# A change to a kernel

A Trainium2 kernel in raw Bass. Each change is traced through the code before it is run; then its result is given, and at the end why.

## The inputs

The reference program's inputs, by name, type and shape:

~~~text
x: float32 [64, 128, 256]
adj: int32 [64, 128, 128]
L0_gnn_ln1_g: float32 [256]
L0_gnn_ln1_b: float32 [256]
L0_gnn_ln2_g: float32 [256]
L0_gnn_ln2_b: float32 [256]
L0_gnn_wq: float32 [256, 256]
L0_gnn_bq: float32 [256]
L0_gnn_wk: float32 [256, 256]
L0_gnn_bk: float32 [256]
L0_gnn_wv: float32 [256, 256]
L0_gnn_bv: float32 [256]
L0_gnn_wo: float32 [256, 256]
L0_gnn_bo: float32 [256]
L0_gnn_w1: float32 [256, 1024]
L0_gnn_b1: float32 [1024]
L0_gnn_w2: float32 [1024, 256]
L0_gnn_b2: float32 [256]
L1_gnn_Wq: float32 [256, 256]
L1_gnn_Wk: float32 [256, 256]
L1_gnn_Wv: float32 [256, 256]
L1_gnn_Wo: float32 [256, 256]
L1_gnn_bo: float32 [256]
L1_gnn_gamma: float32 [256]
L1_gnn_beta: float32 [256]
~~~

## The kernel

This version passes the check below. Parts that the changes do not touch are left out, as marked.

~~~python
import concourse.bass as bass
from concourse import mybir
from contextlib import ExitStack
GRAPHS, NODES, D = 64, 128, 256
HEADS = 8
HD = D // HEADS
HIDDEN = 4 * D
PER = 4
GROUPS = GRAPHS // PER + 1
TOK = PER * NODES
KT = D // 128
HT = HIDDEN // 128
HPT = 128 // HD
# ... lines 14 to 22 left out
    return 2 if isinstance(g, int) and g in (0, GROUPS - 1) else PER
# ... lines 24 to 27 left out
def pair0(g):
    return 0 if isinstance(g, int) and g == 0 else 2 * g - 1
def ln0(g):
    return 0 if isinstance(g, int) and g == 0 else 13 * g - 6
def ln_end(g):
    return ln0(g) + 3 * size(g) + 1
# ... lines 34 to 39 left out
def build(nc, x, adj, ln1_g, ln1_b, ln2_g, ln2_b, wq, bq, wk, bk, wv, bv, wo, bo, w1, b1, w2, b2,
# ... lines 41 to 49 left out
    with ExitStack() as ctx:
# ... lines 51 to 72 left out
        minus_half = sb("minus_half", [128, PER])
        probe = sb("probe", [128, 1])
# ... lines 75 to 140 left out
        bank = [ctx.enter_context(nc.psum_tensor(f"bank{i}", [128, 512], f32)) for i in range(8)]
# ... lines 142 to 180 left out
        pe_s, pe_pT, pe_av, pe_wo = sem("pe_s"), sem("pe_pT"), sem("pe_av"), sem("pe_wo")
# ... lines 182 to 187 left out
        act_k, act_q, act_v = sem("act_k"), sem("act_q"), sem("act_v")
# ... lines 189 to 193 left out
        act_t, act_vo = sem("act_t"), sem("act_vo")
        act_p1, act_p1T = sem("act_p1"), sem("act_p1T")
        ln_dve = {n: sem(f"ln{n}_dve") for n in (1, 2, 3)}
# ... lines 197 to 206 left out
        dve_t, dve_vo = sem("dve_t"), sem("dve_vo")
# ... lines 208 to 223 left out
        def _(sp):
            def load_x(g):
                if not (isinstance(g, int) and g <= 1):
                    sp.wait_ge(ln_dve[1], ln0(g))
# ... lines 228 to 237 left out
            def store_blocks(g, q):
                sp.wait_ge(dve_blocks, blocks_done(g, q, HPT - 1))
# ... lines 240 to 276 left out
            def turn(gp, gc):
# ... lines 278 to 301 left out
        def _(pe):
# ... lines 303 to 340 left out
            def shifts_up(part):
                if part == 0:
                    pe.wait_ge(w_load["w1"], 32)
                    pe.wait_ge(act_v, 1)
# ... lines 345 to 363 left out
            def l1_product(k, m):
# ... lines 365 to 367 left out
                else:
                    pe.wait_ge(dve_l1, 1)
                    pe.wait_ge(act_v, 3)
# ... lines 371 to 376 left out
            def norm_transpose(g):
                if isinstance(g, int) and g == 2:
                    pe.wait_ge(dve_l1, 1)
                pe.wait_ge(ln_dve[1], ln_end(g))
# ... lines 381 to 386 left out
            def project_k(g, m):
                if isinstance(g, int) and g <= 2:
# ... lines 389 to 391 left out
                    if g == 2 and m == 1:
                        pe.wait_ge(act_v, pair0(g) + 1)
# ... lines 394 to 399 left out
            def project_q(g, m):
# ... lines 401 to 409 left out
            def project_v(g, q):
# ... lines 411 to 416 left out
                elif not (isinstance(g, int) and g < 3):
                    pe.wait_ge(*((dve_x1, pair0(g) - 1), (dve_vo, g - 2))[q])
# ... lines 419 to 423 left out
            def scores(g, q):
# ... lines 425 to 450 left out
            def attend(g, q):
                if by_blocks(g):
                    pe.wait_ge(park_load[q], 16 * g - 16)
                    if not is_last(g):
                        pe.wait_ge(dve_h, HT * g - HT + 7 + q)
# ... lines 456 to 458 left out
                pe.wait_ge(act_v, pair0(g) + q + 1)
# ... lines 460 to 465 left out
            def out_project(g, q):
                if isinstance(g, int) and g == 0:
                    pe.wait_ge(dve_wo, 1)
                pe.wait_ge(dve_attn, pair0(g) + q + 1)
                for b in range(2):
                    for t in range(KT):
                        last = mm3(bank[at("wo", g)[q]][:, row(b)], both(avT_of[q], ALL, 2 * b + t), both(wo_p, ALL, t),
                                   t == 0, t == KT - 1)
                last.then_inc(pe_wo, 1)
            def n2_transpose(g, B):
# ... lines 476 to 479 left out
                pe.wait_ge(ln_dve[2], ln_end(g))
# ... lines 481 to 484 left out
            def mlp_up(g, j, A):
                if j == 0:
                    pe.wait_ge(dve_n2T, 2 * g + 2)
                if is_last(g):
                    if j >= 4:
                        pe.wait_ge(dve_h, HT * g + j - 3)
                elif isinstance(g, int) and g == 0:
                    if j == 4:
                        pe.wait_ge(act_v, 2)
                    elif j == 6:
                        pe.wait_ge(dve_lo, SPLIT["qk1"])
                elif j == 2:
                    pe.wait_ge(dve_y, graph0(g) - 2 if not isinstance(g, int) or g > 1 else graph0(g))
                elif j == 3:
                    pe.wait_ge(dve_y, graph0(g))
                    if isinstance(g, int) and g == 1:
                        pe.wait_ge(act_v, pair0(g + 2))
                elif j >= 4:
                    pe.wait_ge(dve_h, HT * g + j - 3)
# ... lines 504 to 507 left out
            def mlp_down(g, q, graphs=(0, 1)):
                if q == 0 and graphs[0] == 0:
                    pe.wait_ge(dve_h, HT * g + (7 if isinstance(g, int) and g == 0 else 5))
                for b in [2 * q + i for i in graphs]:
                    for i in range(HT):
                        j = hidden(g, i)
                        if b == 0:
                            pe.wait_ge(dve_h, HT * g + i + 1)
# ... lines 516 to 519 left out
            def last_down(g, b, tiles):
                if b == 0 and tiles[0] == 0:
                    pe.wait_ge(dve_h, HT * g + 5)
                for j in tiles:
                    if b == 0:
                        pe.wait_ge(dve_h, HT * g + j + 1)
# ... lines 526 to 529 left out
            def x2_transpose(g):
                pe.wait_ge(dve_x2, pair0(g) + (size(g) if is_last(g) else size(g) // 2))
                if isinstance(g, int) and g == 0:
                    pe.wait_ge(dve_lo, SPLIT["vo1"])
                for t in range(KT):
                    for b in range(size(g)):
                        last = tr(bank[at("x2", g)[t]][:, nodes(b)], home("x2", g)[:, b, 128 * t:128 * t + 128], ident[:, :])
                    last.then_inc(pe_x2T, 1)
            def t_project(g):
# ... lines 539 to 547 left out
            def scores1(g):
                pe.wait_ge(act_t, g + 1)
                pe.wait_ge(dve_t, g + 1)
                for b in range(size(g)):
                    for t in range(KT):
                        last = mm(bank[at("s1", g)][:, nodes(b)], home("tT", g)[:, t, nodes(b)], home("x2T_f", g)[:, t, nodes(b)],
                                  start=(t == 0), stop=(t == KT - 1))
                last.then_inc(pe_s1, 1)
            def vo_project(g, q, P):
                if isinstance(g, int) and g == 0:
                    pe.wait_ge(dve_lo, SPLIT["vo1"])
                if P and q == 0:
                    pe.wait_ge(act_v, pair0(g + 2) + 1)
# ... lines 561 to 567 left out
            def p1_transpose(g):
                if isinstance(g, int) and g == GROUPS - 2:
                    pe.wait_ge(dve_vo, g)
                elif not (is_last(g) or isinstance(g, int) and g == 0):
                    pe.wait_ge(act_vo, g + 1)
                for b in range(size(g)):
                    pe.wait_ge(act_p1, graph0(g) + b + 1)
                    last = tr(bank[at("p1", g)][:, nodes(b)], home("p1", g)[:, b, :], ident[:, :])
                last.then_inc(pe_p1T, 1)
            def attend1(g, q):
# ... lines 578 to 585 left out
            def attend1_pairs(g):
                pe.wait_ge(act_vo, g + 1)
                if size(g) > 2:
                    pe.wait_ge(dve_vo, g)
                for q in pairs(g):
                    attend1(g, q)
            def turn(gp, ga, gb):
# ... lines 593 to 619 left out
                if size(gp) > 2:
                    project_v(gp, 1)
                pe.wait_ge(act_vo, gb + 1)
                attend1(gb, 0)
                pe.wait_ge(dve_vo, gb)
                if size(gp) > 2:
                    pe.wait_ge(act_v, pair0(gp) + 2)
                attend1(gb, 1)
            def first_turn():
                pe.wait_ge(dve_lo, SPLIT["w1"])
                for j in range(6):
                    mlp_up(0, j, True)
                p_transpose(1, 0)
                mlp_up(0, 6, True)
                attend(1, 0)
                mlp_up(0, 7, True)
                out_project(1, 0)
                pe.wait_ge(dve_x1, 2)
                scores(1, 1)
                l1_transpose(2)
                project_v(1, 1)
                pe.wait_ge(dve_lo, SPLIT["w2"])
                mlp_down(0, 0)
                norm_transpose(2)
# ... lines 644 to 646 left out
                project_v(2, 0)
                x2_transpose(0)
                project_k(2, 0)
                p_transpose(1, 1)
                project_k(2, 1)
                attend(1, 1)
                project_q(2, 0)
                out_project(1, 1)
                project_q(2, 1)
                t_project(0)
                scores(2, 0)
                pe.wait_ge(act_q, 6)
                scores1(0)
# ... lines 660 to 668 stand in the diff
                mlp_up(gb, 4, True)
                attend(ga, 0)
                mlp_up(gb, 5, True)
                mlp_up(gb, 6, True)
                out_project(ga, 0)
                mlp_up(gb, 7, True)
                mlp_down(gb, 0)
                n2_transpose(ga, False)
                mlp_down(gb, 1)
                for j in range(4):
                    mlp_up(ga, j, False)
                x2_transpose(gb)
                for j in range(4, HT):
                    mlp_up(ga, j, False)
                t_project(gb)
                vo_project(gb, 0, False)
                scores1(gb)
                last_down(ga, 0, range(0, HT))
                last_down(ga, 1, range(0, 2))
                p1_transpose(gb)
                last_down(ga, 1, range(2, HT))
                pe.wait_ge(dve_vo, gb)
                attend1(gb, 0)
                x2_transpose(ga)
                vo_project(gb, 1, False)
                t_project(ga)
                pe.wait_ge(act_vo, gb + 1)
                attend1(gb, 1)
                scores1(ga)
                vo_project(ga, 0, False)
                p1_transpose(ga)
                pe.wait_ge(act_vo, ga + 1)
                attend1(ga, 0)
# ... lines 702 to 705 left out
            norm_transpose(0)
# ... lines 707 to 709 left out
            project_k(0, 0)
            project_k(0, 1)
            pe.wait_ge(dve_lo, SPLIT["wq"])
            project_q(0, 0)
            project_q(0, 1)
            scores(0, 0)
            shift_v()
            pe.wait_ge(dve_lo, SPLIT["wv"])
            project_v(0, 0)
            shift_bo()
            norm_transpose(1)
            shifts_up(0)
            project_k(1, 0)
            project_k(1, 1)
            l1_transpose(0)
            p_transpose(0, 0)
            shifts_up(1)
            attend(0, 0)
            project_q(1, 0)
            out_project(0, 0)
            project_q(1, 1)
            l1_transpose(1)
            shifts_up(2)
            scores(1, 0)
            n2_transpose(0, False)
            l1_product(0, 0)
# ... lines 736 to 742 stand in the diff
            last_turn(GROUPS - 1, GROUPS - 2)
        @block.scalar
        def _(act):
            run = nc.scalar.activation
            for n, src, k in vectors[:4]:
                act.dma_start(vec_rows[first_col[n]:first_col[n] + k, :], src.rearrange("(t p) -> t p", p=128)).then_inc(vec_load, 16)
            def identity(dst, src, **kw):
                return run(dst, src, ACT.Identity, **kw)
            def high(n, w, gain=None):
                act.wait_ge(w_load[n], 16)
                for t in range(KT):
                    last = run(w[0][:, t, :], raw[n][:, t, :], ACT.Copy, scale=gain[:, t:t + 1])
                last.then_inc(act_hi, 1)
            def high_w1():
                act.wait_ge(w_load["w1"], 32)
                for t in range(KT):
                    last = run(w1_p[0][:, t, :], w1_raw[t], ACT.Copy, scale=cols["ln2_g"][:, t:t + 1])
                last.then_inc(act_hi, 1)
            def high_w2():
                act.wait_ge(w_load["w2"], 32)
                for i in range(2):
                    last = run(w2_p[0][:, 4 * i:4 * i + 4, :], w2_raw[i], ACT.Copy)
                last.then_inc(act_hi, 1)
            def layer1_high(k):
                w, scale = ((qk1_p, SCALE1), (vo1_p, 1.0))[k]
                act.wait_ge(pe_l1_mm, 1 + k)
                run(w[0][:, :, :], bank[l1_mm_bank[k]][:, :].rearrange("p (m d) -> p m d", m=KT), ACT.Copy,
                    scale=scale).then_inc(act_hi, 1)
            def l1_copy(i, n):
                act.wait_ge(pe_l1, 1 + i)
                run(l1_T[n], bank[l1_bank[i]][:, :].rearrange("p (c d) -> p c d", c=KT), ACT.Identity).then_inc(act_l1, 1)
            def nxT_copy(g):
                for t in range(KT):
                    act.wait_ge(pe_nxT, 2 * g + t + 1)
                    identity(nxT[0][:, t, toks(g)], bank[at("nx", g)[t]][:, toks(g)]).then_inc(act_nxT, 1)
            def k_copy(g, t):
                act.wait_ge(pe_k, 2 * g + t + 1)
                if t == 0:
                    act.wait_ge(pe_s, pair0(g))
                    if isinstance(g, int) and g == 1:
                        act.wait_ge(dve_wo, 1)
                run(kT[:, t, toks(g)], bank[at("k", g)[t]][:, toks(g)], ACT.Identity, bias=cols["bk"][:, t:t + 1]).then_inc(act_k, 1)
            def q_copy(g, t):
                act.wait_ge(pe_q, 2 * g + t + 1)
                run(qT[:, t, toks(g)], bank[at("q", g)[t]][:, toks(g)], ACT.Identity, bias=cols["bq"][:, t:t + 1]).then_inc(act_q, 1)
            def v_copy(g, q):
                act.wait_ge(pe_v, pair0(g) + q + 1)
                act.wait_ge(pe_av, pair0(g) - 1 if q == 0 and not (isinstance(g, int) and g < 2) else pair0(g))
                identity(v[:, of_pair(q), :, :],
                         bank[at("v", g)[q]][:, :].rearrange("p (b h d) -> p b h d", b=2, h=HEADS)).then_inc(act_v, 1)
            def exps(g, q, r):
# ... lines 794 to 799 left out
                for place in range(4):
                    scored, part = bank[r][:, NODES * place:NODES * place + NODES], p_s[:, r, place, :]
                    to, of = (part, scored) if by_blocks(g) else (scored, part)
                    last = run(to, of, ACT.Exp, scale=-1.0,
                               bias=neg_max[:, r, place:place + 1], accum_out=psum[:, r, place:place + 1])
                last.then_inc(act_p, 1)
            def pT_copy(g, q, r):
                act.wait_ge(pe_pT, 4 * (pair0(g) + q) + r + 1)
                run(pT_of[q][:, r, :, :], bank[r][:, :].rearrange("p (h n) -> p h n", h=4), ACT.Identity).then_inc(act_pT, 1)
            def high_wo():
                act.wait_ge(w_load["wo"], 16)
                run(wo_p[0][:, :, :], raw["wo"], ACT.Copy).then_inc(act_wo, 1)
            def attn_high(g, q):
                act.wait_ge(pe_av, pair0(g) + q + 1)
                act.wait_ge(pe_wo, pair0(g))
                identity(avT_of[q][0], bank[at("av", g)[q]][:, :].rearrange("p (h n) -> p h n", h=4)).then_inc(act_attn, 1)
            def n2T_copy(g):
                for t in range(KT):
                    act.wait_ge(pe_n2T, 2 * g + t + 1)
                    identity(n2T[0][:, t, toks(g)], bank[at("n2", g)[t]][:, toks(g)]).then_inc(act_n2T, 1)
            def gelu(g, i):
# ... lines 821 to 825 left out
                else:
                    act.wait_ge(pe_up, HT * g + j + 1)
                h = up_place(g, j)
                run(h, h, ACT.Gelu, bias=cols["b1"][:, j:j + 1]).then_inc(act_h, 1)
                act.wait_ge(act_h, HT * g + i + 1)
                act.wait_ge(pe_down, pair0(g))
                identity(hT[0][:, j, toks(g)], h).then_inc(act_h_hi, 1)
            def x2T_copy(g, tiles=range(KT)):
                for t in tiles:
                    act.wait_ge(pe_x2T, 2 * g + t + 1)
                    identity(home("x2T_f", g)[:, t, toks(g)], bank[at("x2", g)[t]][:, toks(g)]).then_inc(act_x2T, 1)
            def x2T_high(g, tiles=range(KT)):
                for t in tiles:
                    act.wait_ge(act_x2T, 2 * g + t + 1)
                    identity(home("x2T", g)[0][:, t, toks(g)], home("x2T_f", g)[:, t, toks(g)]).then_inc(act_x2T_hi, 1)
# ... lines 841 to 847 left out
            def t_copy(g):
                act.wait_ge(pe_t, 2 * g + 1)
                run(home("tT", g)[:, 0, toks(g)], bank[at("t", g)[0]][:, toks(g)], ACT.Identity).then_inc(act_t, 1)
            def exps1(g):
                act.wait_ge(dve_s1, g + 1)
                act.wait_ge(dve_r1, g)
                for b in range(size(g)):
                    p = home("p1", g)[:, b, :]
                    run(p, p, ACT.Exp, scale=-1.0, bias=neg_max1[:, b:b + 1],
                        accum_out=sum1[:, b:b + 1]).then_inc(act_p1, 1)
            def vo_copy(g, q=0):
                act.wait_ge(pe_vo, pair0(g) + q + 1)
                run(home("vo", g)[:, of_pair(q), :], bank[at("vo", g)[q]][:, :].rearrange("p (b d) -> p b d", b=2), ACT.Identity).then_inc(act_vo, 1)
            def p1T_copy(g):
                act.wait_ge(pe_p1T, g + 1)
                run(home("p1T", g)[:, 0:size(g), :], bank[at("p1", g)][:, toks(g)].rearrange("p (b n) -> p b n", b=size(g)),
                    ACT.Identity).then_inc(act_p1T, 1)
            def turn(gp, ga, gb):
# ... lines 866 to 884 left out
                for t in range(KT):
                    x2T_copy(gb, (t,))
                    x2T_high(gb, (t,))
                if whole:
                    exps(gp, 1, 2)
                    exps(gp, 1, 3)
                v_copy(gp, 0)
                t_copy(gb)
                vo_copy(gb)
                exps1(gb)
                n2T_copy(ga)
                p1T_copy(gb)
                if whole:
                    v_copy(gp, 1)
            def first_turn():
                run(probe[:, :], minus_half[:, 0:1], ACT.Gelu)
                pT_copy(1, 0, 0)
                pT_copy(1, 0, 2)
                gelu(0, 0)
                gelu(0, 1)
                attn_high(1, 0)
                for j in range(2, HT):
                    gelu(0, j)
                run(probe[:, :], minus_half[:, 0:1], ACT.Exp)
                v_copy(1, 1)
                exps(1, 1, 0)
                exps(1, 1, 1)
                exps(1, 1, 2)
                exps(1, 1, 3)
                nxT_copy(2)
                layer1_high(1)
                v_copy(2, 0)
                x2T_copy(0)
                x2T_high(0)
                pT_copy(1, 1, 0)
                pT_copy(1, 1, 2)
                k_copy(2, 0)
                attn_high(1, 1)
                k_copy(2, 1)
# ... lines 924 to 942 stand in the diff
                gelu(gb, 1)
                for j in range(2, 5):
                    gelu(gb, j)
                attn_high(ga, 0)
                for j in range(5, HT):
                    gelu(gb, j)
                n2T_copy(ga)
                for j in range(4):
                    gelu(ga, j)
                x2T_copy(gb)
                x2T_high(gb)
                for j in range(4, HT):
                    gelu(ga, j)
                t_copy(gb)
                run(probe[:, :], minus_half[:, 0:1], ACT.Exp)
                exps1(gb)
                p1T_copy(gb)
                last_x2T(ga)
                vo_copy(gb, 1)
                t_copy(ga)
                exps1(ga)
                vo_copy(ga)
                p1T_copy(ga)
            act.wait_ge(dve_half, 1)
            run(probe[:, :], minus_half[:, 0:1], ACT.Exp)
            act.wait_ge(dve_cols, 1)
            high("wk", wk_p, cols["ln1_g"])
            nxT_copy(0)
# ... lines 971 to 974 left out
            k_copy(0, 0)
            k_copy(0, 1)
            q_copy(0, 0)
            q_copy(0, 1)
            high_wo()
            exps(0, 0, 0)
            v_copy(0, 0)
            exps(0, 0, 1)
            nxT_copy(1)
            exps(0, 0, 2)
            exps(0, 0, 3)
            k_copy(1, 0)
            pT_copy(0, 0, 0)
            pT_copy(0, 0, 2)
            k_copy(1, 1)
            l1_copy(0, "wq1")
            attn_high(0, 0)
            high_w1()
            q_copy(1, 0)
            q_copy(1, 1)
            l1_copy(1, "wk1")
            high_w2()
            n2T_copy(0)
            exps(1, 0, 0)
            exps(1, 0, 1)
            v_copy(1, 0)
            exps(1, 0, 2)
# ... lines 1002 to 1008 stand in the diff
            last_turn(GROUPS - 1, GROUPS - 2)
        @block.vector
        def _(dve):
            V = nc.vector
            V.memset(minus_half[:, :], -0.5).then_inc(dve_half, 1)
            def low(dst, src, hi, gain=None):
                if gain is None:
                    return V.tensor_tensor(dst, src, hi.bitcast(f32), ALU.subtract)
                return V.scalar_tensor_tensor(out=dst, in0=src, scalar=gain, in1=hi.bitcast(f32),
                                              op0=ALU.mult, op1=ALU.subtract)
# ... lines 1019 to 1039 left out
            def low_weight(n, w, gain):
                dve.wait_ge(act_hi, SPLIT[n])
                for t in range(KT):
                    last = low(w[1][:, t, :], raw[n][:, t, :], w[0][:, t, :], gain[:, t:t + 1])
# ... lines 1044 to 1061 left out
            def sums(n, g, src, graphs):
                for b in graphs:
                    V.bn_stats(ln_of(n, g)["stats"][:, b, :], src[:, b, :]).then_inc(ln_dve[n], 1)
            def moments(n, g):
# ... lines 1066 to 1082 left out
            def sums1(g):
                if isinstance(g, int) and g == 0:
                    dve.wait_ge(x0_load, 16)
                else:
                    dve.wait_ge(x_load, 16 * g)
                sums(1, g, x_of(g), range(size(g)))
            def norm1(g):
                if not (isinstance(g, int) and g < 2):
                    dve.wait_ge(pe_n2T, 2 * g - 2)
                normed(1, g, x_of(g), nx)
            def nxT_low(g):
                for t in range(KT):
                    dve.wait_ge(act_nxT, 2 * g + t + 1)
                    low(nxT[1][:, t, toks(g)], bank[at("nx", g)[t]][:, toks(g)], nxT[0][:, t, toks(g)]).then_inc(dve_nxT, 1)
            def biased(g, q, r):
# ... lines 1098 to 1109 left out
            def inverse(g, q, r):
                dve.wait_ge(act_p, 4 * (pair0(g) + q) + r + 1)
                V.reciprocal(rsum[:, r, :], psum[:, r, :]).then_inc(dve_r, 1)
# ... lines 1113 to 1118 left out
            def blocks(g, q, r):
# ... lines 1120 to 1133 left out
            def attn_low(g, q):
                dve.wait_ge(act_attn, pair0(g) + q + 1)
                low(avT_of[q][1], bank[at("av", g)[q]][:, :].rearrange("p (h n) -> p h n", h=4),
                    avT_of[q][0]).then_inc(dve_attn, 1)
            def residual1(g, q, B):
                dve.wait_ge(pe_wo, pair0(g) + q + 1)
                if q == 0:
                    dve.wait_ge(pool_xbo, g + 1)
                    if B:
                        dve.wait_ge(pool_x1b, g)
                V.tensor_tensor(x1[:, of_pair(q), :], bank[at("wo", g)[q]][:, :].rearrange("p (b d) -> p b d", b=2),
                                x_bo[:, of_pair(q), :], ALU.add).then_inc(dve_x1, 1)
            def sums2(g, q):
                dve.wait_ge(dve_x1, pair0(g) + q + 1)
                dve.sem_inc(stand_dve, 1)
                sums(2, g, x1, (2 * q, 2 * q + 1))
            def norm2(g):
                normed(2, g, x1, nx)
            def n2T_low(g):
                for t in range(KT):
                    dve.wait_ge(act_n2T, 2 * g + t + 1)
                    low(n2T[1][:, t, toks(g)], bank[at("n2", g)[t]][:, toks(g)], n2T[0][:, t, toks(g)]).then_inc(dve_n2T, 1)
            def h_low(g, i):
                j = hidden(g, i)
                dve.wait_ge(act_h_hi, HT * g + i + 1)
                low(hT[1][:, j, toks(g)], up_place(g, j), hT[0][:, j, toks(g)]).then_inc(dve_h, 1)
# ... lines 1160 to 1164 left out
            def residual2(g, q):
                dve.wait_ge(pe_down, pair0(g) + q + 1)
                if q == 0:
                    dve.wait_ge(pool_x1b, g + 1)
                    dve.wait_ge(dve_y, graph0(g))
                V.tensor_tensor(home("x2", g)[:, of_pair(q), :], bank[at("down", g)[q]][:, :].rearrange("p (b d) -> p b d", b=2),
                                x1_b2[:, of_pair(q), :], ALU.add).then_inc(dve_x2, 1)
            def x2T_low(g):
                for t in range(KT):
                    dve.wait_ge(act_x2T_hi, 2 * g + t + 1)
                    x_p = home("x2T", g)
                    low(x_p[1][:, t, toks(g)], bank[at("x2", g)[t]][:, toks(g)], x_p[0][:, t, toks(g)]).then_inc(dve_x2T, 1)
            def t_copy(g):
                dve.wait_ge(pe_t, 2 * g + 2)
                V.tensor_copy(home("tT", g)[:, 1, toks(g)], bank[at("t", g)[1]][:, toks(g)]).then_inc(dve_t, 1)
            def biased1(g):
                dve.wait_ge(pe_s1, g + 1)
                dve.wait_ge(pool_pen1, g + 1)
                dve.sem_inc(stand_dve, 1)
                for b in range(size(g)):
                    last = V.tensor_tensor_reduce(home("p1", g)[:, b, :], bank[at("s1", g)][:, NODES * b:NODES * b + NODES],
                                                  pen1[:, b, :], -1.0, -3.0 * MASKED, ALU.add, ALU.min, neg_max1[:, b:b + 1])
                last.then_inc(dve_s1, 1)
            def vo_copy(g, q=1):
                dve.wait_ge(pe_vo, pair0(g) + q + 1)
                V.tensor_copy(vo[:, of_pair(q), :], bank[at("vo", g)[q]][:, :].rearrange("p (b d) -> p b d", b=2)).then_inc(dve_vo, 1)
            def inverse_sums1(g):
                dve.wait_ge(act_p1, graph0(g) + size(g))
                V.reciprocal(rsum1[:, 0:size(g)], sum1[:, 0:size(g)]).then_inc(dve_r1, 1)
            def residual3(g, q):
# ... lines 1195 to 1207 left out
            def sums3(g):
                dve.wait_ge(dve_y, graph0(g) + size(g))
                dve.sem_inc(stand_dve, 1)
                sums(3, g, home("y", g), range(size(g)))
            def norm3(g):
                normed(3, g, home("y", g), home("y", g))
# ... lines 1214 to 1236 left out
            def end_shifted(u):
                g, q = END[u]
                o, t = home("y", g), ln_of(3, g)
                dve.wait_ge(end_pool, u + 1)
                dve.wait_ge(end_dve, 7 * u + 7)
                for b in (2 * q, 2 * q + 1):
                    V.scalar_tensor_tensor(out=o[:, b, :], in0=o[:, b, :], scalar=t["rstd"][:, b:b + 1], in1=rows["beta"][:, :],
                                           op0=ALU.mult, op1=ALU.add).then_inc(dve_out, 1)
            def turn(gp, ga, gb, gc):
                whole = size(gp) > 2
                sums1(gp)
                moments(1, gp)
                h_low(gb, 0)
# ... lines 1250 to 1258 stand in the diff
                h_low(gb, 5)
                h_low(gb, 6)
                h_low(gb, 7)
                norm3(gc)
                attn_low(ga, 0)
                attn_low(ga, 1)
                for r in range(HPT):
                    biased(gp, 0, r)
                inverse(gp, 0, 0)
                inverse(gp, 0, 1)
                inverse(gp, 0, 2)
                blocks(gp, 0, 0)
                inverse(gp, 0, 3)
                residual2(gb, 0)
                blocks(gp, 0, 1)
                blocks(gp, 0, 2)
                blocks(gp, 0, 3)
                if whole:
                    biased(gp, 1, 0)
                    biased(gp, 1, 1)
                    biased(gp, 1, 2)
                residual2(gb, 1)
                if whole:
                    biased(gp, 1, 3)
                    inverse(gp, 1, 0)
                    inverse(gp, 1, 1)
                residual1(ga, 0, True)
                x2T_low(gb)
                residual1(ga, 1, True)
                sums2(ga, 0)
                sums2(ga, 1)
                if whole:
                    inverse(gp, 1, 2)
                moments(2, ga)
                if whole:
                    blocks(gp, 1, 0)
                t_copy(gb)
                if whole:
                    inverse(gp, 1, 3)
# ... lines 1298 to 1306 left out
                n2T_low(ga)
                inverse_sums1(gb)
                residual3(gb, 0)
                residual3(gb, 1)
            def first_turn():
# ... lines 1312 to 1316 left out
                sums1(2)
                h_low(0, 0)
                attn_low(1, 0)
                moments(1, 2)
                for j in range(1, 4):
                    h_low(0, j)
                residual1(1, 0, True)
                h_low(0, 4)
                sums2(1, 0)
                for j in range(5, HT):
                    h_low(0, j)
                l1_copy(2, "wv1")
                biased(1, 1, 0)
                norm1(2)
                for r in range(1, HPT):
                    biased(1, 1, r)
                residual2(0, 0)
                divided(1, 1, 0)
                nxT_low(2)
                divided(1, 1, 1)
                l1_low(1, "vo1", vo1_p, 1.0)
                divided(1, 1, 2)
                x2T_low(0)
                divided(1, 1, 3)
                pT_copy(1, 1, 1)
                pT_copy(1, 1, 3)
                attn_low(1, 1)
                residual1(1, 1, True)
                t_copy(0)
# ... lines 1346 to 1371 stand in the diff
                moments(3, gc)
                h_low(gb, 1)
                h_low(gb, 2)
                attn_low(ga, 0)
                h_low(gb, 3)
                norm3(gc)
                residual1(ga, 0, True)
                h_low(gb, 4)
                sums2(ga, 0)
                moments(2, ga)
                h_low(gb, 5)
                h_low(gb, 6)
                h_low(gb, 7)
                norm2(ga)
                residual2(gb, 0)
                n2T_low(ga)
                residual2(gb, 1)
                for j in range(4):
                    h_low(ga, j)
                x2T_low(gb)
                for j in range(4, HT):
                    h_low(ga, j)
                t_copy(gb)
                vo_copy(gb, 0)
                biased1(gb)
                inverse_sums1(gb)
                last_residual2(ga, 0)
                last_residual2(ga, 1)
                residual3(gb, 0)
                x2T_low(ga)
# ... lines 1402 to 1404 left out
                t_copy(ga)
                residual3(gb, 1)
                end_shifted(0)
                biased1(ga)
# ... lines 1409 to 1424 left out
            norm1(0)
            low_weight("wk", wk_p, cols["ln1_g"])
            nxT_low(0)
# ... lines 1428 to 1430 left out
            sums1(1)
            moments(1, 1)
            low_wo()
            biased(0, 0, 0)
            shift_v()
            biased(0, 0, 1)
            norm1(1)
            biased(0, 0, 2)
            biased(0, 0, 3)
            shift_bo()
            nxT_low(1)
            shifts_up(0)
            for r in range(HPT):
# ... lines 1444 to 1447 left out
            attn_low(0, 0)
            low_w1(0)
            residual1(0, 0, False)
            sums2(0, 0)
            moments(2, 0)
            shifts_up(2)
            low_w1(1)
            norm2(0)
            biased(1, 0, 0)
            n2T_low(0)
            for r in range(1, HPT):
                biased(1, 0, r)
            divided(1, 0, 0)
            low_w2(0)
# ... lines 1462 to 1468 stand in the diff
            last_turn(GROUPS - 1, GROUPS - 2, GROUPS - 3)
        @block.gpsimd
        def _(pool):
            P = nc.gpsimd
            P.memset(ident[:, :], 0.0).then_inc(pool_ident, 1)
            pool.wait_ge(pool_ident, 1)
            P.affine_select(out=ident[:, :], in_=ident[:, :], compare_op=ALU.not_equal, fill=1.0, base=0,
                            pattern=[[-1, 128]], channel_multiplier=1).then_inc(pool_ident, 1)
            def row_of(n, k):
                return rows[n][:, None, :].to_broadcast([128, k, D])
            def rstd(n, g):
                k = size(g)
                pool.wait_ge(ln_dve[n], ln0(g) + 2 * k + 1)
                t = ln_of(n, g)
                P.tensor_tensor(t["rstd"][:, 0:k], t["ve"][:, 0:k], minus_half[:, 0:k], ALU.pow).then_inc(ln_pool[n], 1)
            def end_rstd(u):
# ... lines 1485 to 1487 left out
                P.tensor_tensor(t["rstd"][:, of_pair(q)], t["ve"][:, of_pair(q)], minus_half[:, of_pair(q)], ALU.pow).then_inc(end_pool, 1)
            def adjacency(g):
# ... lines 1490 to 1497 left out
            def edges(g):
                k = size(g)
                pool.wait_ge(pool_adj, g + 1)
                pool.wait_ge(pool_bias, g)
                pool.sem_inc(stand_pool, 1)
                P.tensor_scalar(adj_s[:, 0:k, :], adj_g[:, 0:k, :], 0.1, None, ALU.mult).then_inc(pool_edge, 1)
                pool.wait_ge(pool_edge, 2 * g + 1)
                P.tensor_tensor(adj_s[:, 0:k, :], adj_s[:, 0:k, :], adj_g[:, 0:k, :], ALU.mult).then_inc(pool_edge, 1)
            def bias(g):
                k = size(g)
                pool.wait_ge(dve_s, 4 * pair0(g))
                pool.wait_ge(pool_pen0, g + 1)
                pool.wait_ge(pool_edge, 2 * g + 2)
                P.tensor_tensor(bias0[:, 0:k, :], adj_s[:, 0:k, :], pen0[:, 0:k, :], ALU.add).then_inc(pool_bias, 1)
            def mask1(g):
                k = size(g)
                pool.wait_ge(dve_s1, g)
                pool.wait_ge(pool_adj_f, g + 1)
                pool.sem_inc(stand_pool, 1)
                P.tensor_scalar(pen1[:, 0:k, :], adj_f[:, 0:k, :], 0.0, MASKED, ALU.is_equal, ALU.mult).then_inc(pool_pen1, 1)
            def move_up(g):
                k = size(g)
                pool.wait_ge(pool_adj, g + 1)
                pool.wait_ge(pool_pen1, g)
                pool.sem_inc(stand_pool, 1)
                P.tensor_copy(adj_f[:, 0:k, :], adj_g[:, 0:k, :]).then_inc(pool_adj_f, 1)
            def first_x_plus_bo():
                pool.wait_ge(ln_dve[1], ln_end(0))
                pool.wait_ge(dve_shift, 7)
                P.tensor_tensor(x_bo[:, 0:2, :], x_bo[:, 0:2, :], row_of("bo", 2), ALU.add).then_inc(pool_xbo, 1)
            def x_plus_bo(g):
                k = size(g)
                pool.wait_ge(x_load, 16 * g)
                pool.wait_ge(dve_x1, pair0(g))
                P.tensor_tensor(x_bo[:, 0:k, :], xs[:, 0:k, :], row_of("bo", k), ALU.add).then_inc(pool_xbo, 1)
            def x1_plus_b2(g):
                k = size(g)
                pool.wait_ge(dve_x1, pair0(g) + k // 2)
                if isinstance(g, int) and g == 0:
# ... lines 1537 to 1541 left out
            def x2_plus_bo(g):
                k = size(g)
                pool.wait_ge(pe_x2T, 2 * g + 2)
                x = home("x2", g)
                P.tensor_tensor(x[:, 0:k, :], x[:, 0:k, :], row_of("bo1", k), ALU.add).then_inc(pool_x2b, 1)
            def gain(g, graphs):
                pool.wait_ge(ln_dve[3], ln_end(g) - size(g) + graphs)
                o = home("y", g)
                P.tensor_tensor(o[:, 0:graphs, :], o[:, 0:graphs, :], row_of("gamma", graphs), ALU.mult).then_inc(pool_out, 1)
            def offset(g, graphs):
                pool.wait_ge(pool_out, 2 * g + 1)
                o = home("y", g)
                P.tensor_tensor(o[:, 0:graphs, :], o[:, 0:graphs, :], row_of("beta", graphs), ALU.add).then_inc(pool_out, 1)
            def normal(g, q, r):
                pool.wait_ge(dve_r, 4 * (pair0(g) + q) + r + 1)
                P.tensor_tensor(p_s[:, r, :, :], p_s[:, r, :, :], rsum[:, r, :, None].to_broadcast([128, 4, NODES]),
                                ALU.mult).then_inc(pool_p, 1)
            def first_turn():
                rstd(1, 2)
                pool.wait_ge(ln_dve[1], ln_end(2))
                adjacency(2)
                edges(2)
                bias(2)
                x2_plus_bo(0)
                rstd(2, 1)
                pool.wait_ge(ln_dve[2], ln_end(1))
                x_plus_bo(2)
                x1_plus_b2(1)
                mask1(1)
# ... lines 1571 to 1578 stand in the diff
                adjacency(gp)
                edges(gp)
                bias(gp)
                rstd(3, gc)
                gain(gc, size(gc))
                offset(gc, size(gc))
                for r in range(HPT):
                    normal(gp, 0, r)
                x2_plus_bo(gb)
                if size(gp) > 2:
                    for r in range(3):
                        normal(gp, 1, r)
                rstd(2, ga)
                pool.wait_ge(ln_dve[2], ln_end(ga))
                if size(gp) > 2:
                    normal(gp, 1, 3)
                x_plus_bo(gp)
                x1_plus_b2(ga)
                mask1(ga)
                move_up(gp)
            def last_turn(ga, gb, gc):
                rstd(3, gc)
                pool.wait_ge(ln_dve[3], ln_end(gc))
                gain(gc, size(gc))
                offset(gc, size(gc))
                rstd(2, ga)
                pool.wait_ge(ln_dve[2], ln_end(ga))
                x1_plus_b2(ga)
                x2_plus_bo(gb)
                mask1(ga)
                x2_plus_bo(ga)
                for u in range(len(END)):
                    end_rstd(u)
            rstd(1, 0)
            adjacency(0)
            edges(0)
            bias(0)
            move_up(0)
            rstd(1, 1)
            pool.wait_ge(ln_dve[1], ln_end(1))
            first_x_plus_bo()
            adjacency(1)
            edges(1)
            bias(1)
            rstd(2, 0)
            pool.wait_ge(ln_dve[2], ln_end(0))
            x_plus_bo(1)
            mask1(0)
# ... lines 1627 to 1633 stand in the diff
            last_turn(GROUPS - 1, GROUPS - 2, GROUPS - 3)
_INS = ['x', 'adj', 'L0_gnn_ln1_g', 'L0_gnn_ln1_b', 'L0_gnn_ln2_g', 'L0_gnn_ln2_b', 'L0_gnn_wq', 'L0_gnn_bq',
        'L0_gnn_wk', 'L0_gnn_bk', 'L0_gnn_wv', 'L0_gnn_bv', 'L0_gnn_wo', 'L0_gnn_bo', 'L0_gnn_w1', 'L0_gnn_b1',
        'L0_gnn_w2', 'L0_gnn_b2', 'L1_gnn_Wq', 'L1_gnn_Wk', 'L1_gnn_Wv', 'L1_gnn_Wo', 'L1_gnn_bo',
        'L1_gnn_gamma', 'L1_gnn_beta']
def kernel(**inputs):
    import numpy as _np
    import concourse.bacc as _bacc
    from concourse import mybir as _mybir
    from concourse.bass_utils import run_bass_kernel_spmd as _run
    nc = _bacc.Bacc("TRN2", target_bir_lowering=False, num_devices=1)
# ... lines 1645 to 1653 left out
~~~

## The check

Each version is built for the chip and then run in the instruction-level simulator with its race detector on. The run must end, and the outputs must be finite and agree with the reference within bounds. A version can fail by a data race, a semaphore race, a deadlock, NaN or inf, wrong values, a read of memory that it has not written, or a refusal by the build. The simulator fills memory that was never written with NaN and refuses most reads of bytes that still belong to an earlier tile.

## Change 1, to the kernel above

~~~diff
--- before.py
+++ after.py
@@ -660,9 +660,35 @@
                 vo_project(0, 0, False)
                 n2_transpose(1, True)
                 p1_transpose(0)
-                scores(2, 1)
                 project_v(2, 1)
                 attend1_pairs(0)
+            def second_turn():
+                for j in range(HT):
+                    mlp_up(1, j, True)
+                scores(2, 1)
+                mlp_down(1, 0)
+                mlp_down(1, 1)
+                norm_transpose(3)
+                project_k(3, 0)
+                project_k(3, 1)
+                x2_transpose(1)
+                project_q(3, 0)
+                project_q(3, 1)
+                t_project(1)
+                attend(2, 0)
+                attend(2, 1)
+                scores(3, 0)
+                out_project(2, 0)
+                out_project(2, 1)
+                project_v(3, 0)
+                scores1(1)
+                vo_project(1, 0, True)
+                vo_project(1, 1, True)
+                scores(3, 1)
+                n2_transpose(2, True)
+                p1_transpose(1)
+                project_v(3, 1)
+                attend1_pairs(1)
             def last_turn(ga, gb):
                 for j in range(4):
                     mlp_up(gb, j, True)
@@ -736,7 +762,7 @@
             project_v(1, 0)
             l1_product(0, 1)
             first_turn()
-            turn(3, 2, 1)
+            second_turn()
             with pe.Fori(3, GROUPS - 2) as g:
                 turn(g + 1, g, g - 1)
             turn(GROUPS - 1, GROUPS - 2, GROUPS - 3)
@@ -924,19 +950,47 @@
                 q_copy(2, 0)
                 q_copy(2, 1)
                 t_copy(0)
+                exps1(0)
+                vo_copy(0)
                 exps(2, 0, 0)
-                exps(2, 0, 1)
-                exps1(0)
-                exps(2, 0, 2)
-                exps(2, 0, 3)
-                vo_copy(0)
                 n2T_copy(1)
                 p1T_copy(0)
-                exps(2, 1, 0)
-                exps(2, 1, 1)
+                exps(2, 0, 1)
+                exps(2, 0, 2)
                 v_copy(2, 1)
-                exps(2, 1, 2)
-                exps(2, 1, 3)
+                exps(2, 0, 3)
+            def second_turn():
+                run(probe[:, :], minus_half[:, 0:1], ACT.Gelu)
+                for j in range(HT):
+                    gelu(1, j)
+                run(probe[:, :], minus_half[:, 0:1], ACT.Exp)
+                for r in range(HPT):
+                    exps(2, 1, r)
+                nxT_copy(3)
+                k_copy(3, 0)
+                k_copy(3, 1)
+                for t in range(KT):
+                    x2T_copy(1, (t,))
+                    x2T_high(1, (t,))
+                q_copy(3, 0)
+                q_copy(3, 1)
+                t_copy(1)
+                attn_high(2, 0)
+                attn_high(2, 1)
+                exps(3, 0, 0)
+                exps(3, 0, 1)
+                exps(3, 0, 2)
+                v_copy(3, 0)
+                exps(3, 0, 3)
+                vo_copy(1)
+                exps1(1)
+                exps(3, 1, 0)
+                n2T_copy(2)
+                p1T_copy(1)
+                exps(3, 1, 1)
+                v_copy(3, 1)
+                exps(3, 1, 2)
+                exps(3, 1, 3)
             def last_turn(ga, gb):
                 run(probe[:, :], minus_half[:, 0:1], ACT.Gelu)
                 gelu(gb, 0)
@@ -1002,7 +1056,7 @@
             layer1_high(0)
             exps(1, 0, 3)
             first_turn()
-            turn(3, 2, 1)
+            second_turn()
             with act.Fori(3, GROUPS - 2) as g:
                 turn(g + 1, g, g - 1)
             turn(GROUPS - 1, GROUPS - 2, GROUPS - 3)
@@ -1250,9 +1304,6 @@
                 norm1(gp)
                 for j in range(1, 5):
                     h_low(gb, j)
-                if isinstance(ga, int) and ga == 2:
-                    for r in range(HPT):
-                        blocks(ga, 1, r)
                 sums3(gc)
                 nxT_low(gp)
                 moments(3, gc)
@@ -1346,26 +1397,76 @@
                 sums2(1, 1)
                 moments(2, 1)
                 biased(2, 0, 0)
+                biased1(0)
                 norm2(1)
-                biased1(0)
-                biased(2, 0, 1)
-                biased(2, 0, 2)
-                biased(2, 0, 3)
                 inverse_sums1(0)
+                for r in range(1, HPT):
+                    biased(2, 0, r)
                 n2T_low(1)
+                residual3(0, 0)
                 for r in range(HPT):
                     inverse(2, 0, r)
-                biased(2, 1, 0)
-                biased(2, 1, 1)
+            def second_turn():
+                sums1(3)
+                moments(1, 3)
                 blocks(2, 0, 0)
                 blocks(2, 0, 1)
-                biased(2, 1, 2)
-                biased(2, 1, 3)
-                residual3(0, 0)
+                h_low(1, 0)
+                norm1(3)
+                h_low(1, 1)
                 blocks(2, 0, 2)
                 blocks(2, 0, 3)
+                h_low(1, 2)
+                sums3(0)
+                h_low(1, 3)
+                moments(3, 0)
+                h_low(1, 4)
+                h_low(1, 5)
+                norm3(0)
+                h_low(1, 6)
+                h_low(1, 7)
+                for r in range(HPT):
+                    biased(2, 1, r)
+                residual2(1, 0)
                 for r in range(HPT):
                     inverse(2, 1, r)
+                    if r:
+                        blocks(2, 1, r - 1)
+                blocks(2, 1, 3)
+                residual2(1, 1)
+                nxT_low(3)
+                x2T_low(1)
+                t_copy(1)
+                attn_low(2, 0)
+                attn_low(2, 1)
+                for r in range(HPT):
+                    biased(3, 0, r)
+                inverse(3, 0, 0)
+                residual1(2, 0, True)
+                inverse(3, 0, 1)
+                blocks(3, 0, 0)
+                residual1(2, 1, True)
+                sums2(2, 0)
+                sums2(2, 1)
+                inverse(3, 0, 2)
+                moments(2, 2)
+                inverse(3, 0, 3)
+                blocks(3, 0, 1)
+                norm2(2)
+                biased1(1)
+                vo_copy(1)
+                blocks(3, 0, 2)
+                blocks(3, 0, 3)
+                for r in range(HPT):
+                    biased(3, 1, r)
+                n2T_low(2)
+                inverse_sums1(1)
+                for r in range(HPT):
+                    inverse(3, 1, r)
+                residual3(1, 0)
+                residual3(1, 1)
+                for r in range(HPT):
+                    blocks(3, 1, r)
             def last_turn(ga, gb, gc):
                 sums3(gc)
                 h_low(gb, 0)
@@ -1462,7 +1563,7 @@
             divided(1, 0, 1)
             low_w2(1)
             first_turn()
-            turn(3, 2, 1, 0)
+            second_turn()
             with dve.Fori(3, GROUPS - 2) as g:
                 turn(g + 1, g, g - 1, g - 2)
             turn(GROUPS - 1, GROUPS - 2, GROUPS - 3, GROUPS - 4)
@@ -1571,8 +1672,28 @@
                 move_up(2)
                 for r in range(HPT):
                     normal(2, 0, r)
+            def second_turn():
+                rstd(1, 3)
+                pool.wait_ge(ln_dve[1], ln_end(3))
+                adjacency(3)
+                edges(3)
+                rstd(3, 0)
+                gain(0, 2)
+                offset(0, 2)
+                bias(3)
                 for r in range(HPT):
                     normal(2, 1, r)
+                x2_plus_bo(1)
+                for r in range(HPT):
+                    normal(3, 0, r)
+                rstd(2, 2)
+                pool.wait_ge(ln_dve[2], ln_end(2))
+                x_plus_bo(3)
+                x1_plus_b2(2)
+                mask1(2)
+                move_up(3)
+                for r in range(HPT):
+                    normal(3, 1, r)
             def turn(gp, ga, gb, gc):
                 rstd(1, gp)
                 pool.wait_ge(ln_dve[1], ln_end(gp))
@@ -1627,7 +1748,7 @@
             move_up(1)
             x1_plus_b2(0)
             first_turn()
-            turn(3, 2, 1, 0)
+            second_turn()
             with pool.Fori(3, GROUPS - 2) as g:
                 turn(g + 1, g, g - 1, g - 2)
             turn(GROUPS - 1, GROUPS - 2, GROUPS - 3, GROUPS - 4)
~~~

### Trace

1. Hunks in order.
   - PE `first_turn`: `scores(2, 1)` goes. A new `second_turn` runs `mlp_up(1)`, `scores(2, 1)`, `mlp_down(1)`, group 3's projections, group 1's second layer, group 2's attention and `scores(3, *)`. PSUM banks are reused in a new order.
   - PE body: `turn(3, 2, 1)` becomes `second_turn()`.
   - ACT: `exps(2, 1, *)` moves after `gelu(1, *)`, and `exps1(0)` and `vo_copy(0)` move ahead. Touches `p_s`, `neg_max`, `psum`, `act_p`.
   - ACT body call.
   - DVE `turn`: the `ga == 2` case with `blocks(ga, 1, r)` goes.
   - DVE `first_turn`: `blocks(2, 0, *)` and `biased(2, 1, *)` leave, `residual3(0, 0)` comes earlier, and a `second_turn` is added.
   - DVE body call.
   - Pool: `normal(2, 1, r)` moves behind `bias(3)`, with a `second_turn`. Pool body call.
   - The SP queue has no hunk.

2. Constants: `GROUPS` = 17, and `size` is 2 for groups 0 and 16, else 4. `pair0(1)` = 1, `pair0(2)` = 3, `pair0(3)` = 5. `ln0(3)` = 33 and `ln_end(3)` = 46.

3. Do counted semaphores still mean the same events?
   - `dve_s` and `act_p` still run (2,0), (2,1), (3,0), (3,1), each with r ascending.
   - The blocks were (2,0) in `first_turn`, then (2,1) in the removed branch, then group 3. They are now (2,0), (2,1), (3,0), (3,1).
   - `act_v` gives (2,0)=4, (2,1)=5, (3,0)=6, (3,1)=7. `dve_x1` gives residual1(2,0)=4, (2,1)=5.
   
   No count changes meaning. Removing the branch loses no block: `second_turn` issues `blocks(2, 1, 0..3)` once.

4. End of `first_turn`. Can `residual3(0, 0)`, now ahead of `inverse(2, 0, r)`, block?
   - It needs `attend1_pairs(0)`. PE before that needs `norm2(1)`, `exps1(0)`, `p1T_copy(0)`.
   - DVE has issued `biased1(0)`, `norm2(1)`, `inverse_sums1(0)` and `biased(2, 0, *)` by then. ACT runs `exps1(0)` first, then `vo_copy(0)`, `exps(2, 0, 0)`, `n2T_copy(1)`, `p1T_copy(0)`.
   - None of those printed waits needs `inverse(2, 0, r)`. No cycle in printed waits.

5. Start of `second_turn` on PE.
   - `mlp_up(1, 0)` needs `dve_n2T` 4, met in `first_turn`.
   - j=2 needs `dve_y` 2, from `residual3(0, 0)`. j=3 needs `act_v` 5, from `v_copy(2, 1)`, before the gelus on ACT.
   - j=4..7 need `dve_h` 9..12. DVE issues `h_low(1, 0)` after `blocks(2, 0, 1)`; those blocks use `normal(2, 0, r)`, in Pool's `first_turn`.
   
   The middle `h_low` calls sit beside `norm1(3)` and `norm3(0)`. Pool serves `rstd(1, 3)`, then waits `ln_dve[1]` 46, then does `rstd(3, 0)`. DVE has `norm1(3)` before `moments(3, 0)`. The chain closes.

6. Does `bias(3)` ahead of `normal(2, 1, r)` make a cycle? `bias` waits `dve_s` ≥ 4*5 = 20, which is `biased(2, 1, 3)`. DVE issues that before any `inverse(2, 1, r)` or `blocks(2, 1, r - 1)`. It needs `scores(2, 1)`, behind `mlp_up(1, 7)`. No cycle, and `bias0` is overwritten only after its last group 2 reader.

7. Small buffers with the moved exps. `biased(2, 1, r)` rewrites `neg_max[:, r]` after DVE has waited `act_p` in `inverse(2, 0, r)`, so the reader is done. `inverse(3, 0, 0)` comes after `blocks(2, 1, 3)`. Waits inside `blocks` and `exps` are left out, so `p_s` against its block store rests on them.

8. Middle of the turn.
   - `k_copy(3, 0)` waits `pe_s` 5, which is `scores(2, 1)`, so `kT` is not overwritten early. `q_copy(3, *)` follows it on ScalarE's strict FIFO queue, as the Trainium skill's PSUM page states.
   - `x2_transpose(1)` needs `dve_x2` 1+2 = 3, the second `residual2(1, 1)`; that stands after `blocks(2, 1, 3)`, whose pool work step 6 frees.
   - `attend(2, q)` waits `park_load[q]` 16 and `dve_h` 15+q, at most 16. All eight `h_low(1, *)` give 16.
   - `attn_high(2, 0)` waits `pe_av` 4 and `pe_wo` 3.

9. Group 3 against group 2.
   - `project_v(3, 0)` waits `dve_x1` 4. DVE issues `residual1(2, 0)` after `inverse(3, 0, 0)`, which needs `exps(3, 0, 0)`, ahead of `v_copy(3, 0)` on ACT.
   - `exps(3, 0, 3)` follows `v_copy(3, 0)`; `inverse(3, 0, 3)` stands after both residuals. Pool's `rstd(2, 2)` follows `normal(3, 0, 3)`, and DVE issues `inverse(3, 0, 3)` before `norm2(2)`.
   - `vo_project(1, 0, True)` waits `act_v` 6, so ACT must have done `v_copy(3, 0)`; it has no wait on `vo`.
   - `project_v(3, 1)` waits `dve_vo` 1, from DVE `vo_copy(1)`, issued before `biased(3, 1, *)`. All close.

10. Tail. ACT does `exps(3, 1, 0)`, `n2T_copy(2)`, `p1T_copy(1)`, `exps(3, 1, 1)`, `v_copy(3, 1)`. `exps(3, 1, 0)` needs `biased(3, 1, 0)`, issued before `n2T_low(2)`. `n2_transpose(2, True)` needs `norm2(2)`, done. `blocks(3, 1, r)` need Pool's last `normal(3, 1, r)`, preceded by `mask1(2)` (`dve_s1` 2, from `biased1(1)`) and `move_up(3)`. The loop starts with group 3's blocks issued, as the removed `turn` is expected to leave it; that turn's lines 1298 to 1306 are left out.

11. SBUF reuse. `norm1(3)` writes `nx` after `pe_n2T` 4. `norm2(2)` comes after `nxT_low(3)`, whose inputs follow the transposes of `nx`. `residual1(2, 0, True)` waits `pool_x1b` 2. `x1_plus_b2(2)` waits `dve_x1` 5, and DVE issues both `residual2(1, *)` earlier. `tT`, `p1` and `vo` are written after PE products that follow group 0's readers; TensorE matmuls complete in program order by the skill.

12. PSUM. The order k, x2, q, t, av, scores, wo, v, s1, vo is new, while `at` is unchanged. The skill calls simultaneous access of two engines to one bank and quadrant a collision, so each reuse needs a wait. Printed covers include `dve_x2`, `dve_x1`, `dve_vo` and `act_v`. `first_turn` put `pe.wait_ge(act_q, 6)` before `scores1(0)`; here `scores(3, 0)`, `out_project(2, *)` and `vo_project` stand near `scores1(1)`, and ACT's `attn_high(2, *)` follows `q_copy(3, 1)` on its FIFO. `out_project(2, 0)` waits `dve_attn` 4, which implies `attn_high(2, 0)` and hence the q copies done. That would close s1 against ACT's q read, if the two share a bank. The waits in `project_k`, `project_q`, `t_project` and the bank map are left out.

13. SP is unchanged. DVE now issues `sums1(3)`, waiting `x_load` 48, before `blocks(2, 0, *)`. If SP put `store_blocks(2, 0)` before `load_x(3)`, that would be a cycle. SP's sequence is left out; the printed condition of `load_x(3)` is `ln_dve[1]` 33, met in `first_turn`. Nothing printed shows a cycle.

14. Weighing. Every printed wait has its increment ahead of it, counts keep their meaning, and shared buffers are ordered. The riskiest new access is `scores1(1)`. The remaining risk is a deadlock through SP, then a bank race. The forecast is a pass, with moderate confidence.

Verdict before the run: it passes the check (chance of passing: 56 in 100).

### Result

The version failed with a data race.

~~~text
PsumBankConflict: PSUM bank conflict (core 0): PE WRITE(bank7) and the earlier Activation READ(bank7) both use PSUM bank 7, partitions 0-31, and nothing orders them: the earlier instruction is Activation instruction #228 and engine PE is only synchronized with Activation instructions through #223.
Prior Instruction I-3052 : ACT Activation wait:S[pe_av]>=5 out=[dt.float32@v_set+512:[[1024, 128], [1, 512]]] in=[dt.float32@bank7_set:[[512, 128], [1, 512]], 0, 1, 0] func=ActivationFunctionType.Identity  update:S[act_v]++1
Current Instruction I-1353 :  PE Matmult out=[dt.float32@bank7_set:[[512, 128], [1, 256]]] in=[dt.float32@vo_set+512:[[1024, 128], [1, 256]], dt.float32@p1T_set+256:[[512, 128], [1, 128]]] start_tensor_calc=True stop_tensor_calc=True tile_size=(128, 128) tile_position=(0, 0) 
~~~

## Trying a fix

The PE write to bank 7 reads `vo_set+512` and `p1T_set+256`, the third graph of a group of four, so it is the first product of `attend1(1, 1)`. The Activation read, #228, writes `v_set+512` after `pe_av` >= 5, which is `pair0(3)`: it is `v_copy(3, 1)`. PE is synchronized only through #223. `project_v(3, 1)` fills bank 7, then `attend1_pairs(1)` reuses it, waiting only for `act_vo` 2 and `dve_vo` 1. The replaced `turn` waited for `act_v` at `pair0(gp) + 2`, here 7, before `attend1(gb, 1)`; the new call dropped that. The repair restores this wait between the two products, where `turn` has it. `attend1_pairs(0)` needs none: group 0 has a single pair.

~~~diff
--- before.py
+++ after.py
@@ -689,5 +689,9 @@
                 p1_transpose(1)
                 project_v(3, 1)
-                attend1_pairs(1)
+                pe.wait_ge(act_vo, 2)
+                attend1(1, 0)
+                pe.wait_ge(dve_vo, 1)
+                pe.wait_ge(act_v, pair0(3) + 2)
+                attend1(1, 1)
             def last_turn(ga, gb):
                 for j in range(4):
~~~

The seventh `act_v` increment is `v_copy(3, 1)`, so bank 7 is read before it is overwritten. That copy needs `project_v(3, 1)` and earlier work, and the failing run reached it without `attend1(1, 1)`, so no cycle is added. The next `act_v` increment follows on the same engine. A fault at the loop's entry could still show: `exps(3, 1, 3)` ends after the copy, though `inverse(3, 1, 3)` and `residual3(1, 0)` order it before `mlp_up(2, 2)`. A pass is likelier than not. Chance of passing: 73 in 100.

The patched version passed the check.

The run confirms that ordering `attend1(1, 1)` after `v_copy(3, 1)` cures the reported fault; the patched version was not run on a chip. The patch gives up the freedom to start that product, and the PE work queued behind it, while the copy is pending. It also moves the `dve_vo` wait behind `attend1(1, 0)`; by its printed lines `project_v(3, 1)` has already waited for that count. "waiting only for `act_vo` 2 and `dve_vo` 1" holds for `attend1_pairs`; the body of `attend1`, `pairs`, the bank map and the loop's `mlp_up` calls are left out, so what the try says of `attend1_pairs(0)` and `mlp_up(2, 2)` is likely.

## Why change 1 failed

The deciding rule, in the message and the Trainium skill's PSUM page: two engines on one bank and quadrant must be ordered. Before the change, the inline `pe.wait_ge(act_v, pair0(gp) + 2)` in `turn` protected the bank; `attend1_pairs` never held that wait. A chip would be exposed too: a collision, or group 3's v overwritten before its copy (not run).

The trace in hindsight. Step 12 went wrong, and step 10 passed over the place. Step 12 said "each reuse needs a wait" and then listed "`dve_x2`, `dve_x1`, `dve_vo` and `act_v`" as covers, without assigning one to each PSUM write. It tested only `scores1(1)`. Step 10 walked ACT's tail to `v_copy(3, 1)` but never looked at `attend1_pairs(1)`, the last PE call of `second_turn`.

Comparing the end of the replaced `turn` with `second_turn` would have shown the loss: no printed `act_v` wait stands after `project_v(3, 1)` in the new code. The `act_v` wait that step 9 found near the end, in `vo_project(1, 0, True)`, is 6, one short of the 7 that the patched version waits for.

Step 14's "shared buffers are ordered" is therefore false, and its "riskiest new access", `scores1(1)`, was not the access that raced. The count in step 3 that decides the case, `act_v` 7 for (3,1), holds.

To carry over. When a specialised turn replaces a generic one, list every wait standing inline in the old turn and find its counterpart, or another chain of waits that gives the same order; a helper such as `attend1_pairs` may lack the one that protects a PSUM bank from another engine's pending read.
